# A change to a kernel

A Trainium2 kernel in raw Bass. Each change is traced through the code before it is run; then its result is given, and at the end why.

## The inputs

The reference program's inputs, by name, type and shape:

~~~text
L0_attn_x: float32 [8, 512, 256]
L0_attn_w_qkv: float32 [256, 768]
L0_attn_b_qkv: float32 [768]
L0_attn_w_out: float32 [256, 256]
L0_attn_b_out: float32 [256]
L0_ffn_wqkv: float32 [2, 256, 1536]
L0_ffn_q_scale: float32 [2, 64]
L0_ffn_k_scale: float32 [2, 64]
L0_ffn_wo: float32 [2, 512, 256]
L0_ffn_ln_g: float32 [2, 256]
L0_ffn_ln_b: float32 [2, 256]
L0_ffn_w1: float32 [2, 256, 1364]
L0_ffn_b1: float32 [2, 1364]
L0_ffn_w2: float32 [2, 682, 256]
L0_ffn_b2: float32 [2, 256]
~~~

## The kernel

This version passes the check below. Parts that the changes do not touch are left out, as marked.

~~~python
from contextlib import ExitStack
from dataclasses import dataclass
import numpy as np
import concourse.bass as bass
from concourse import mybir
F32 = mybir.dt.float32
F32R = mybir.dt.float32r
BF16 = mybir.dt.bfloat16
ALU = mybir.AluOpType
ACT = mybir.ActivationFunctionType
AX = mybir.AxisListType
P = 128
NEG = -1.0e30
MADE = 15
LN_EPS = 1e-5
NB, S, DM = 8, 512, 256
TB = S // P
KT = DM // P
AH, AD = 16, 16
HP = 4
AG = AH // HP
FH, FD = 8, 64
INNER = FH * FD
HID = 682
DEPTH = 2
def wait_apart(eng, K, sem, value):
    if not isinstance(value, int):
        value = eng.snap(eng.to_reg(value))
        eng.wait_ge(K["made"], MADE)
    eng.wait_ge(sem, value)
def constants(nc, ctx):
    sb = lambda name, shape, dt: ctx.enter_context(nc.sbuf_tensor(name, shape, dt))
    return {
        "half": sb("half", [P, TB], F32),
        "least": sb("least", [P, 2], F32),
        "ident": sb("ident", [P, P], F32),
        "identb": sb("identb", [P, P], BF16),
        "window": sb("window", [P, 2, P], BF16),
        "window_sw": sb("window_sw", [P, 2, P], BF16),
        "made": ctx.enter_context(nc.semaphore("const_made")),
    }
def make_constants(pool, k):
    made = k["made"]
    pool.memset(k["ident"][:, :], 0.0).then_inc(made, 1)
    pool.wait_ge(made, 1)
    pool.affine_select(out=k["ident"][:, :], in_=k["ident"][:, :], compare_op=ALU.not_equal, fill=1.0, base=0,
                       pattern=[[-1, P]], channel_multiplier=1).then_inc(made, 1)
    pool.memset(k["identb"][:, :], 0.0).then_inc(made, 1)
    pool.memset(k["window"][:, :, :], 0.0).then_inc(made, 1)
    pool.memset(k["window_sw"][:, :, :], 0.0).then_inc(made, 1)
    pool.wait_ge(made, 5)
    pool.affine_select(out=k["identb"][:, :], in_=k["identb"][:, :], compare_op=ALU.not_equal, fill=1.0, base=0,
                       pattern=[[-1, P]], channel_multiplier=1).then_inc(made, 1)
    for m, n, sign in ((k["window"], 1, -1), (k["window"], 0, 1)):
        pool.affine_select(out=m[:, n, :], in_=m[:, n, :], compare_op=ALU.is_ge, fill=NEG, base=0,
                           pattern=[[sign, P]], channel_multiplier=-sign).then_inc(made, 1)
    for at in (0, P // 2):
        pool.wait_ge(made, 8 + 4 * at // P)
        m = k["window_sw"][at:at + P // 2]
        pool.affine_select(out=m[:, 0, :], in_=m[:, 0, :], compare_op=ALU.is_ge, fill=NEG, base=at - P // 2,
                           pattern=[[1, P]], channel_multiplier=-1).then_inc(made, 1)
        pool.affine_select(out=m[:, 1, :], in_=m[:, 1, :], compare_op=ALU.is_ge, fill=NEG, base=P // 2 - at,
                           pattern=[[-1, P]], channel_multiplier=1).then_inc(made, 1)
    pool.wait_ge(made, 12)
    pool.memset(k["half"][:, :], -0.5).then_inc(made, 1)
    pool.memset(k["least"][:, 0:1], -1e-24).then_inc(made, 1)
    pool.memset(k["least"][:, 1:2], 1e-24).then_inc(made, 1)
    pool.wait_ge(made, MADE)
class Stage:
    def __init__(self, steps, ahead, opening, base, **engines):
        self.steps, self.ahead, self.opening, self.base, self.engines = steps, ahead, opening, base, engines
@dataclass
class Left:
    front: tuple
    maxima: tuple
    scores: tuple
    sums: tuple
    queries: tuple
    values: tuple = None
    tables: tuple = None
    rots: tuple = ()
def parse(text):
    return [(name, int(i)) for name, i in (s.rsplit(":", 1) for s in text.split())]
def follow(eng, engine, stages, joins):
    do = [stage.engines[engine](eng) for stage in stages]
    for name, i in stages[0].opening:
        do[0](name, i, 0)
    for n, stage in enumerate(stages):
        with eng.Fori(0, NB - 1) as it:
            for step in stage.steps:
                do[n](*step, it + (stage.base + 1) if step in stage.ahead else it + stage.base)
        for name, i in joins[n]:
            if name[0] == "+":
                do[n + 1](name[1:], i, stages[n + 1].base)
            else:
                do[n](name, i, stage.base + NB - 1)
class Banks:
    def __init__(self, nc, ctx):
        self.double = [ctx.enter_context(nc.psum_tensor(f"d{n}", [P, 2, S], F32)) for n in range(2)]
        self.single = [ctx.enter_context(nc.psum_tensor(f"b{n}", [P, S], F32)) for n in range(4)]
def shared(nc, ctx, prefix, table):
    def sem(name):
        if name not in table:
            table[name] = ctx.enter_context(nc.semaphore(prefix + name))
        return table[name]
    return sem
ROOM = 206400
PLACES = [
    dict(w=0, work=32768, xt=69632, Q=77888, K=98368, V=114752, rots=122944, xr=127040, negm=131136, mrow=135232,
         PT=140352, PS=156736, rr=162880, pick=166976, zt=172096, zh=180288, zl=188480, wo=196672),
    dict(w=131136, work=163968, xt=155712, Q=100416, K=0, V=16384, rots=200832, xr=94976, negm=40960, mrow=45056,
         PT=50688, PS=67072, rr=73216, pick=93696, zt=77312, zh=85504, zl=32768, wo=122944)]
class ZeroRows:
    def __init__(self, nc, ctx, rows):
        self.rows, self.tile = rows, ctx.enter_context(nc.sbuf_tensor("zero_row", [NB, DM // 4], F32))
        self.made, self.out = ctx.enter_context(nc.semaphore("zero_set")), ctx.enter_context(nc.semaphore("zero_out"))
    def set(self, dve):
        dve.memset(self.tile[:, :], 0.0).then_inc(self.made, 1)
    def store(self, sp):
        sp.wait_ge(self.made, 1)
# ... lines 121 to 125 left out
def first_attention(nc, ctx, K, at, banks, scr, w, xin, rows_out, zeros, ahead, x, w_qkv, b_qkv, w_out, b_out, dst):
    sb = lambda name, shape, dt=F32: ctx.enter_context(nc.sbuf_tensor("a_" + name, shape, dt))
    put = lambda offset, name, shape, dt=F32: at(offset, "a_" + name, shape, dt)
    sem = lambda name: ctx.enter_context(nc.semaphore("a_" + name))
    w_hi, w_lo = (t[:, 0:KT * 3 * DM].rearrange("p (k n) -> p k n", k=KT) for t in w)
    wo_hi, wo_lo = put(180288, "wo_hi", [P, AG, DM], F32R), put(184384, "wo_lo", [P, AG, DM], F32R)
    bqk = sb("bqk", [P, 4])
# ... lines 133 to 140 left out
    negm = sb("negm", [P, TB, AH])
    mrow = put(122944, "mrow", [HP, AG, S], F32R)
    QOFF = [0, 512, 896, 1152]
    PT = put(131136, "PT", [P, 2, HP, 1280])
    ahead_raw = [put(offset, f"ahead{k}", [P, 3 * INNER])[:, :] for k, offset in enumerate((40960, 69632))]
    room = PT[:, 0].rearrange("p h q -> p (h q)")
    w_raw = room[:, 0:KT * 3 * DM].rearrange("p (k n) -> p k n", k=KT)
    wo = room[:, KT * 3 * DM:KT * 3 * DM + AG * DM].rearrange("p (g n) -> p g n", g=AG)
    NC = S // 32
    ot, on = put(196672, "ot", [P, NC, 32]), put(198720, "on", [P, NC, 32], F32R)
    zn, rc = put(200768, "zn", [P, NC, AD]), sb("rc", [P, NC])
    ztf = put(201792, "ztf", [P, S])
    zt = put(172096, "zt", [P, AG, S], F32R)
    xr = put(188480, "xr", [P, TB, DM])
    y, out = put(192576, "y", [P, TB, DM]), rows_out
    st, mv = sb("st", [P, TB, 6]), sb("mv", [P, TB, 2])
    ve, rs, nb, half = sb("ve", [P, TB]), sb("rs", [P, TB]), sb("nb", [P, TB]), K["half"]
# ... lines 158 to 172 left out
    mx_full, max_done, sc_full, exp_done = sem("mx_full"), sem("max_done"), sem("sc_full"), sem("exp_done")
    y_full, y_done = sem("y_full"), sem("y_done")
    mt_full, mrow_done, masked = sem("mt_full"), sem("mrow_done"), sem("masked")
# ... lines 176 to 186 left out
    STEPS = parse("""
        f_x:0 f_xe:0 st:8 sm:27 sm:28 mt:2 st:9 xr:0 f_qe:0 f_qk:0 f_qe:1 f_load:0 st:10 sm:29 f_qk:1 sm:30
        f_qk:2 ms:2 sm:31 st:11 ms:3 z0:0 pv:0 f_qe:2 mt:3 st:12 f_qe:3 z1:0 f_qk:3 st:13 pv:1 f_sm:0 st:14
        f_sm:1 f_sm:2 st:15 f_sm:3 ms:4 st:16 z2:0 f_sm:4 f_sm:5 z0:1 st:17 ms:5 f_sm:6 st:18 f_sm:7 st:19
        f_sm:8 z1:1 st:20 f_load:1 f_sm:9 f_sm:10 st:21 f_sm:11 f_mt:0 f_load:2 st:22 f_sm:12 f_sm:13 ms:6
        f_sm:14 st:23 pv:2 z3:0 f_st:0 z2:1 z0:2 ms:7 f_load:3 z1:2 f_sm:15 z0:3 pv:3 z3:1 f_sm:16 z2:2 f_st:1
        f_v:0 f_ms:0 z1:3 f_st:2 z3:2 f_mt:1 z2:3 f_sm:17 f_v:1 f_sm:18 f_v:2 z3:3 f_st:3 f_sm:19 out:0
        f_sm:20 f_st:4 out:1 f_sm:21 f_st:5 out:2 out:3 f_st:6 f_ms:1 f_sm:22 f_sm:23 f_st:7 f_v:3 f_sm:24
        f_sm:25 f_sm:26 end:0""")
    FIRST = [s for s in STEPS if s[0][0] == "f"]
    OPENING = parse("""
        f_xe:0 f_x:0 f_qe:0 f_qk:0 f_qk:1 f_qk:2 f_qe:1 f_qk:3 f_qe:2 f_sm:0 f_sm:1 f_sm:2 f_load:0 f_sm:3
        f_sm:4 f_load:1 f_sm:5 f_sm:6 f_qe:3 f_sm:7 f_sm:8 f_sm:9 f_mt:0 f_sm:10 f_sm:11 f_load:2 f_sm:12
        f_v:0 f_st:0 f_load:3 f_sm:13 f_sm:14 f_sm:15 f_st:1 f_sm:16 f_st:2 f_ms:0 f_sm:17 f_sm:18 nw:0 f_st:3
        f_mt:1 f_st:4 f_sm:19 f_ms:1 f_sm:20 f_st:5 f_v:1 f_v:2 f_sm:21 f_sm:22 f_st:6 f_sm:23 f_sm:24 f_v:3
        f_sm:25 f_st:7 f_sm:26""")
    def sync(sp):
# ... lines 204 to 214 left out
        def do(name, i, b):
            if name == "f_x":
# ... lines 217 to 219 left out
            elif name == "f_qe":
# ... lines 221 to 241 left out
            elif name in ("mt", "f_mt"):
# ... lines 243 to 262 left out
    def gpsimd(pool):
# ... lines 264 to 266 left out
        pool.affine_select(out=tri[:, 0, :], in_=tri[:, 0, :], compare_op=ALU.is_ge, fill=NEG, base=0,
                           pattern=[[1, P]], channel_multiplier=-1).then_inc(tri_set, 1)
        for n, at in enumerate((0, ODD)):
            half_rows = tri[at:at + ODD, 1, :]
            pool.wait_ge(tri_set, 2 + n)
            pool.affine_select(out=half_rows, in_=half_rows, compare_op=ALU.is_ge, fill=NEG, base=at - ODD,
                               pattern=[[1, P]], channel_multiplier=-1).then_inc(tri_set, 1)
# ... lines 274 to 276 left out
        def do(name, i, b):
            if name == "xr":
                pool.wait_ge(y_done, b * TB)
                pool.dma_start(xr[:, :, :], x[b].rearrange("(t p) d -> p t d", p=P)).then_inc(xr_in, 16)
            elif name == "f_qe":
# ... lines 282 to 285 left out
            elif name in ("ms", "f_ms"):
                g, late = i // 2, i % 2
                wait_apart(pool, K, exp_done, 2 * (b * EU + GE * g + GE - 1 + late))
                for j in (2 * late, 2 * late + 1):
                    diag = PT[:, g % 2, :, QOFF[j]:QOFF[j] + P]
                    pool.affine_select(out=diag, in_=diag, compare_op=ALU.is_ge, fill=0.0, base=0,
                                       pattern=[[0, HP], [1, P]], channel_multiplier=-1).then_inc(masked, 1)
            elif name == "z1" and i < AG - 1:
                wait_apart(pool, K, norm, b * 8 + 2 * i + 2)
                pool.tensor_copy(on[:, :, 0:AD], zn[:, :, :]).then_inc(zn_split, 1)
                pool.wait_ge(zn_split, b * 8 + 2 * i + 1)
                pool.tensor_tensor(on[:, :, AD:2 * AD], zn[:, :, :], on[:, :, 0:AD], ALU.subtract)\
# ... lines 298 to 311 left out
    def scalar(act):
        nc.scalar.preload_act_table_set("natural_log_exp_and_others")
        def do(name, i, b):
            if name == "f_xe":
# ... lines 316 to 319 left out
                if isinstance(b, int):
                    act.wait_ge(K["made"], MADE)
# ... lines 322 to 325 left out
            elif name == "f_qe":
# ... lines 327 to 347 left out
            elif name in ("mt", "f_mt"):
# ... lines 349 to 351 left out
            elif name in ("st", "f_st"):
# ... lines 353 to 356 left out
                for hh in range(2):
                    act.wait_ge(sc_full, 2 * (b * EU + i) + hh + 1)
                    nc.scalar.activation(PT[:, p // PG % 2, 2 * (p % PG) + hh, QOFF[t]:QOFF[t] + nq],
                                         SC[hh][:, 0:nq], ACT.Exp, scale=AD ** -0.5).then_inc(exp_done, 1)
# ... lines 361 to 364 left out
    def vector(dve):
# ... lines 366 to 370 left out
        def do(name, i, b):
            if name == "f_xe":
# ... lines 373 to 383 left out
            elif name in ("sm", "f_sm"):
                p, q = i // TB, i % TB
                nk = P * (q + 1)
                if isinstance(b, int) and (name, i) == ("f_sm", 4):
# ... lines 388 to 393 left out
            elif name == "f_v":
# ... lines 395 to 399 left out
            elif name == "xr":
                dve.wait_ge(b_loaded, 64)
                dve.wait_ge(xr_in, b * 16 + 16)
                dve.tensor_tensor(xr[:, :, :], xr[:, :, :],
                                  bo[:, :].unsqueeze(1).to_broadcast([P, TB, DM]), ALU.add)\
# ... lines 405 to 412 left out
            elif name == "z1":
                dve.wait_ge(norm, b * 8 + 2 * i + 1)
                dve.wait_ge(z_turned, b * AG + i)
                dve.tensor_tensor(zn[:, :, :], ot[:, :, 0:AD],
                                  rc[:, :].unsqueeze(2).to_broadcast([P, NC, AD]), ALU.mult)\
                    .then_inc(norm, 1)
                if i == AG - 1:
                    dve.wait_ge(norm, b * 8 + 2 * i + 2)
                    dve.tensor_copy(on[:, :, 0:AD], zn[:, :, :]).then_inc(zn_split, 1)
                    dve.wait_ge(zn_split, b * 8 + 2 * i + 1)
                    dve.tensor_tensor(on[:, :, AD:2 * AD], zn[:, :, :], on[:, :, 0:AD], ALU.subtract)\
# ... lines 424 to 429 left out
            elif name == "out":
# ... lines 431 to 434 left out
                dve.tensor_tensor(y[:, i, :], Y_IN[i][:, 0:DM], xr[:, i, :], ALU.add)\
                    .then_inc(y_done, 1)
                dve.wait_ge(y_done, b * TB + i + 1)
                dve.bn_stats(st[:, i, :], y[:, i, :]).then_inc(stats, 1)
                if i == TB - 1:
                    for t in range(TB):
                        wait_apart(dve, K, stats, b * TB + t + 1)
                        m = dve.bn_aggr(mv[:, t, :], st[:, t, :])
# ... lines 443 to 446 left out
    def tensor(pe):
# ... lines 448 to 454 left out
        def do(name, i, b):
            if name == "f_x":
                pe.wait_ge(x_in, b * 16 + 16)
                for h in range(KT):
# ... lines 459 to 463 left out
                    if isinstance(b, int):
                        pe.wait_ge(K["made"], 2)
# ... lines 466 to 469 left out
            elif name == "f_qk":
# ... lines 471 to 486 left out
            elif name == "f_v":
# ... lines 488 to 505 left out
            elif name in ("sm", "f_sm"):
# ... lines 507 to 513 left out
                if i == 0:
                    pe.wait_ge(tri_set, 4)
                    pe.wait_ge(K["made"], MADE)
# ... lines 517 to 527 left out
            elif name in ("mt", "f_mt"):
# ... lines 529 to 550 left out
            elif name in ("st", "f_st"):
# ... lines 552 to 556 left out
                for hh in range(2):
                    rows = slice(ODD * hh, ODD * hh + ODD)
                    bank_wait(exp_done, b, EU, i, hh)
# ... lines 560 to 569 left out
            elif name == "pv":
                pe.wait_ge(masked, 4 * (b * AG + i + 1))
# ... lines 572 to 584 left out
                for j in range(TB):
                    for hh in range(HP):
                        m = pe.matmul(O_IN[i][32 * hh:32 * hh + 32, P * j:S], V[:, j, HP * i + hh, :],
                                      PT[:, i % 2, hh, QOFF[j]:QOFF[j] + S - P * j],
# ... lines 589 to 607 left out
    left = Left(front=(max_done, NB * MU), maxima=(max_done, NB * MU), scores=(y_done, NB * TB),
                sums=(exp_done, 2 * NB * EU), queries=(sc_full, 2 * NB * EU), values=(o_full, NB * AG),
                tables=(o_full, NB * AG), rots=((m_in[0], NB * 32), (m_in[1], NB * 32)))
    return Stage(STEPS, FIRST, OPENING, 0, sync=sync, gpsimd=gpsimd, scalar=scalar, vector=vector, tensor=tensor), left
class LocalWeights:
    def __init__(self, nc, ctx, lay, at, place, w, xin, x, wqkv, wo_w):
        sem = lambda name: ctx.enter_context(nc.semaphore(f"lw{lay}_" + name))
# ... lines 615 to 640 left out
            dve.tensor_tensor(self.w_lo[:, n, :], raw[n], self.w_hi[:, n, :], ALU.subtract).then_inc(self.lo_done, 1)
        else:
            dve.tensor_tensor(self.wo_lo[:, :, :], self.wo[:, :, :], self.wo_hi[:, :, :], ALU.subtract)\
                .then_inc(self.lo_done, 1)
def local_attention(nc, ctx, K, at, place, banks, sem, lay, before, own, ahead, rows_out, x, q_scale, k_scale, rot, dst):
    sb = lambda name, shape, dt=F32: ctx.enter_context(nc.sbuf_tensor(f"l{lay}_" + name, shape, dt))
    put = lambda spot, name, shape, dt=F32, off=0: at(place[spot] + off, f"l{lay}_" + name, shape, dt)
    w_hi, w_lo, wo_hi, wo_lo, xin, x_in = own.w_hi, own.w_lo, own.wo_hi, own.wo_lo, own.xin, own.x_in
    scales = sb("scales", [P, 2, FD])
    rots = put("rots", "rots", [P, 2, 2, TB, FD])
    xt_hi, xt_lo = (put("xt", f"xt{n}", [P, KT, S + 1], F32R, 4128 * n) for n in range(2))
    t1, t2 = put("work", "t1", [P, 2, 2, INNER]), put("work", "t2", [P, 2, 2, INNER], off=8192)
    qk = put("work", "qk", [P, TB, 2, INNER], off=16384)
    sq = put("work", "sq", [P, 2, INNER], off=32768)
    ss, inv, least = sb("ss", [P, 2, 2 * FH]), sb("inv", [P, 2, 2 * FH]), K["least"]
    QH, QL = (put("Q", f"Q{n}", [P, FH // 2, S + P], F32R, 10240 * n) for n in range(2))
    KH, KL = (put("K", f"K{n}", [P, FH // 2, S], F32R, 8192 * n) for n in range(2))
    LOW = 32
    negm = put("negm", "negm", [P, TB, 2, P])
    mrow = put("mrow", "mrow", [P, 2, S + P], F32R)
    pick = put("pick", "pick", [P, 2, P], F32R)
    V = put("V", "V", [P, TB, INNER])
    ones = put("pick", "ones", [P, FD], off=1024)
    PT = put("PT", "PT", [P, 2, 2, TB, 2 * P])
    PS = put("PS", "PS", [P, 2, 2, TB - 1, P])
    rr = put("rr", "rr", [P, 2, S])
    zt = put("zt", "zt", [P, INNER // P, S])
    zh, zl = put("zh", "zh", [P, INNER // P, S], F32R), put("zl", "zl", [P, INNER // P, S], F32R)
    xr, out = put("xr", "xr", [P, TB, DM]), rows_out
    FB = [banks.double[0][:, n, :] for n in range(2)]
    MX = [banks.double[1][:, n, :] for n in range(2)]
    SC = banks.single[0:2]
    OB, SB = banks.single[2:4]
    YB = [OB, SB]
    base, end = lay * NB, lay * NB + NB
    small = sem("small")
    q_set, negm_set, pick_zero, pick_set = sem("q_set"), sem("negm_set"), sem("pick_zero"), sem("pick_set")
    rots_in, rots_done = sem("rots_in"), sem("rots_done")
    front_full, hi_done = sem("front_full"), sem("hi_done")
    front_free, v_done = sem("front_free"), sem("v_done")
    sq_done, ss_raw = sem("sq_done"), sem("ss_raw")
    log_done, inv_done = sem("log_done"), sem("inv_done")
    summed, rotated = sem("summed"), sem("rotated")
    mx_full, max_done, sc_full, exp_done = sem("mx_full"), sem("max_done"), sem("sc_full"), sem("exp_done")
    ps_done, masked = sem("ps_done"), sem("masked")
    mt_full, mrow_done = sem("mt_full"), sem("mrow_done")
    o_full, ln_done, rr_done, z_done = sem("o_full"), sem("ln_done"), sem("rr_done"), sem("z_done")
    zh_done, zl_done = sem("zh_done"), sem("zl_done")
    y_full, y_done = sem("y_full"), sem("y_done")
    xr_in, stored = sem("xr_in"), ahead.ready
    NF, QK_AT, T_AT, V_AT = 22, 2, 10, 18
    FREED = V_AT
    PAIRS, UNITS = FH // 2, FH // 2 * TB // 2
    STEPS = parse("""
        f_x:0 f_xe:0 sm:4 st:0 f_qk:0 f_qe:0 f_qe:1 f_qk:1 st:1 ms:0 sm:5 ps:0 f_qk:2 f_iv:0 f_qe:2 st:2
        f_qe:3 f_qk:3 st:3 ms:1 ps:1 sm:6 f_iv:1 f_qe:4 f_qk:4 f_qk:5 sm:7 f_qe:5 z:0 f_iv:2 zn:0 pv:0 sv:0 f_qk:6
        f_qe:6 mt:1 f_qe:7 f_qk:7 st:4 f_iv:3 pv:1 st:5 ms:2 ps:2 z:1 sv:1 st:6 f_t:0 zn:1 pv:2 f_te:0 z:2 sv:2
        f_sm:0 f_te:1 f_t:1 zn:2 st:7 ms:3 ps:3 f_sm:1 f_t:2 zs:0 pv:3 f_te:2 f_sm:2 zs:1 zs:2 f_te:3 f_t:3 sv:3
        f_sm:3 z:3 xr:0 f_v:0 zn:3 zs:3 f_v:1 f_mt:0 f_v:2 out:0 out:1 out:2 f_v:3 out:3""")
    FIRST = [s for s in STEPS if s[0][0] == "f"]
    def sync(sp):
        def do(name, i, b):
            if name == "rl":
                sp.dma_start(scales[:, 0, :], q_scale.partition_broadcast(P)).then_inc(rots_in, 16)
                sp.dma_start(scales[:, 1, :], k_scale.partition_broadcast(P)).then_inc(rots_in, 16)
                for signal, count in before.rots:
                    sp.wait_ge(signal, count)
                for w in range(2):
                    for c in range(2):
                        sp.dma_start(rots[:, w, c, :, :], rot[w, c].rearrange("(t p) d -> p t d", p=P))\
                            .then_inc(rots_in, 16)
            elif name == "f_x":
                if not isinstance(b, int):
                    sp.wait_ge(front_full, (b - 1) * NF + 2)
                    sp.wait_ge(own.ready, 16 * NB - 16)
                    sp.wait_ge(own.last, 16)
                    sp.dma_start(xin[:, :, :], x[b - base].rearrange("(t p) d -> p t d", p=P)).then_inc(x_in, 16)
            elif name == "xr":
                sp.wait_ge(y_done, b * TB)
                sp.wait_ge(own.ready, 16 * NB - 16)
                sp.wait_ge(own.last, 16)
                sp.dma_start(xr[:, :, :], x[b - base].rearrange("(t p) d -> p t d", p=P)).then_inc(xr_in, 16)
            elif name == "nw":
                sp.wait_ge(front_full, end * NF)
                ahead.load(sp)
            elif name == "nx":
                sp.wait_ge(front_full, end * NF)
                sp.wait_ge(stored, 16)
                ahead.load_h(sp, 0)
            elif name == "out" and i == TB - 1 and isinstance(b, int):
                sp.wait_ge(y_done, end * TB)
                sp.dma_start(dst[NB - 1, 1:1 + S].rearrange("(t p) d -> p t d", p=P), out[:, :, :])\
                    .then_inc(ahead.last, 16)
        return do
    def gpsimd(pool):
        def do(name, i, b):
            if name == "edge":
                pool.wait_ge(own.lo_done, KT)
                pool.memset(xt_hi[:, 1, 0:1].bitcast(F32), 0.0).then_inc(small, 1)
                pool.memset(xt_lo[:, 1, 0:1].bitcast(F32), 0.0).then_inc(small, 1)
            elif name == "pick":
                pool.wait_ge(*before.tables)
                pool.memset(ones[:, :], 1.0).then_inc(pick_zero, 1)
                pool.memset(pick[:, :, :].bitcast(F32), 0.0).then_inc(pick_zero, 1)
                pool.wait_ge(pick_zero, 2 * lay + 2)
                for hh in range(2):
                    for pp in range(2):
                        r = FD * hh + LOW * pp
                        pool.memset(pick[r:r + 1, pp, :].bitcast(F32), 1.0).then_inc(pick_set, 1)
                pool.wait_ge(pick_set, 4 * lay + 4)
            elif name == "f_qe":
                w, par = i % 2, i // 2 % 2
                pool.wait_ge(front_free, b * FREED + QK_AT + i + 1)
                pool.tensor_tensor(t1[:, par, w, :], t1[:, par, w, :], t2[:, par, w, :], ALU.add)\
                    .then_inc(summed, 1)
            elif name == "f_iv":
                n, par = b * TB + i, i % 2
                pool.wait_ge(inv_done, n + 1)
                for w in range(2):
                    pool.wait_ge(summed, 2 * n + w + 1)
                    pool.tensor_tensor(qk[:, i, w, :].rearrange("p (h d) -> p h d", d=FD),
                                       t1[:, par, w, :].rearrange("p (h d) -> p h d", d=FD),
                                       inv[:, par, FH * w:FH * w + FH].unsqueeze(2)
                                       .to_broadcast([P, FH, FD]), ALU.mult).then_inc(rotated, 1)
            elif name == "ms":
                wait_apart(pool, K, exp_done, 2 * (b * UNITS + 2 * i + 2))
                for hh in range(2):
                    past = PT[:, i % 2, hh, 0:TB - 1, P:2 * P]
                    pool.affine_select(out=past, in_=past, compare_op=ALU.is_ge, fill=0.0, base=0,
                                       pattern=[[0, TB - 1], [-1, P]], channel_multiplier=1).then_inc(masked, 1)
            elif name == "ps":
                pool.wait_ge(masked, 2 * (b * PAIRS + i + 1))
                pool.wait_ge(o_full, b * PAIRS + max(i - 1, 0))
                pool.tensor_tensor(PS[:, i % 2], PT[:, i % 2, :, 1:TB, 0:P], PT[:, i % 2, :, 0:TB - 1, P:2 * P],
                                   ALU.add).then_inc(ps_done, 1)
            elif name == "zs":
                pool.wait_ge(zh_done, b * PAIRS + i + 1)
                pool.tensor_tensor(zl[:, i, :], zt[:, i, :], zh[:, i, :], ALU.subtract).then_inc(zl_done, 1)
            elif name == "out" and i == TB - 1 and not isinstance(b, int):
                pool.wait_ge(y_done, b * TB + TB)
                pool.dma_start(dst[b - base, 1:1 + S].rearrange("(t p) d -> p t d", p=P),
                               out[:, :, :]).then_inc(stored, 16)
            elif name == "nz":
                pool.wait_ge(front_full, end * NF)
                ahead.zero(pool)
            elif name == "nm":
                ahead.mix(pool)
        return do
    def scalar(act):
        def do(name, i, b):
            if name == "tab":
                nc.scalar.preload_act_table_set("natural_log_exp_and_others")
            elif name == "f_xe":
                if isinstance(b, int):
                    act.wait_ge(own.lo_done, KT)
                for h in range(KT):
                    act.wait_ge(front_full, b * NF + h + 1)
                    nc.scalar.activation(xt_hi[:, h, h:S + h], FB[h][:, :], ACT.Identity)\
                        .then_inc(hi_done, 1)
            elif name == "f_qe":
                w = i % 2
                act.wait_ge(front_full, b * NF + QK_AT + i + 1)
                if not (isinstance(b, int) and i < 2):
                    act.wait_ge(ss_raw, b * 8 + i - 1)
                nc.scalar.activation(sq[:, w, :], FB[w][:, :], ACT.Square).then_inc(sq_done, 1)
            elif name == "f_iv":
                n, par = b * TB + i, i % 2
                act.wait_ge(ss_raw, 2 * n + 2)
                if not (isinstance(b, int) and i < 2):
                    act.wait_ge(rotated, b * 8 + 2 * i - 2)
                nc.scalar.activation(inv[:, par, :], ss[:, par, :], ACT.Relu, bias=least[:, 0:1])\
                    .then_inc(log_done, 1)
                act.wait_ge(log_done, 2 * n + 1)
                nc.scalar.activation(inv[:, par, :], inv[:, par, :], ACT.Ln, bias=least[:, 1:2])\
                    .then_inc(log_done, 1)
                act.wait_ge(log_done, 2 * n + 2)
                nc.scalar.activation(inv[:, par, :], inv[:, par, :], ACT.Exp, scale=-0.5).then_inc(inv_done, 1)
            elif name == "f_v":
                if isinstance(b, int) and i == 0:
                    act.wait_ge(*before.values)
                act.wait_ge(front_full, b * NF + V_AT + i + 1)
                nc.scalar.activation(V[:, i, :], FB[i % 2][:, :], ACT.Identity).then_inc(v_done, 1)
            elif name == "f_te":
                if isinstance(b, int) and i == 0:
                    act.wait_ge(*before.queries)
# ... lines 826 to 828 left out
            elif name in ("mt", "f_mt"):
                act.wait_ge(mt_full, b * 2 + i + 1)
                nc.scalar.activation(mrow[:, i, 0:S], SB[:, :], ACT.Identity).then_inc(mrow_done, 1)
            elif name == "st":
# ... lines 833 to 835 left out
                for hh in range(2):
                    act.wait_ge(sc_full, 2 * (b * UNITS + i) + hh + 1)
                    nq = 4 * P if j == 0 else 3 * P
                    nc.scalar.activation(PT[:, p % 2, hh, j:j + 2, :].rearrange("p j q -> p (j q)")[:, 0:nq],
                                         SC[hh][:, 0:nq], ACT.Exp, scale=8.0).then_inc(exp_done, 1)
            elif name == "zs":
# ... lines 842 to 854 left out
    def vector(dve):
        H2 = FD // 2
        def rotary_factors():
            dve.wait_ge(rots_in, 96 * lay + 96)
            for w in range(2):
                sc = scales[:, w:w + 1, :].to_broadcast([P, TB, FD])
# ... lines 861 to 865 left out
                dve.tensor_tensor(rots[:, w, 1, :, H2:FD], rots[:, w, 1, :, H2:FD], sc[:, :, 0:H2],
                                  ALU.mult).then_inc(rots_done, 1)
            dve.wait_ge(rots_done, 6 * lay + 6)
        def do(name, i, b):
            if name == "rot":
                rotary_factors()
            elif name == "set":
                dve.wait_ge(*before.queries)
                dve.wait_ge(*before.values)
                dve.memset(negm[:, :, :, :], 0.0).then_inc(negm_set, 1)
                dve.memset(mrow[:, :, S:].bitcast(F32), 0.0).then_inc(q_set, 1)
                dve.memset(QH[:, :, S:].bitcast(F32), 0.0).then_inc(q_set, 1)
                dve.memset(QL[:, :, S:].bitcast(F32), 0.0).then_inc(q_set, 1)
            elif name == "f_xe":
                for h in range(KT):
                    dve.wait_ge(hi_done, b * 10 + h + 1)
                    dve.tensor_tensor(xt_lo[:, h, h:S + h], FB[h][:, :], xt_hi[:, h, h:S + h],
                                      ALU.subtract).then_inc(front_free, 1)
            elif name == "f_qe":
                blk, w, par = i // 2, i % 2, i // 2 % 2
                if not (isinstance(b, int) and blk < 2):
                    dve.wait_ge(rotated, b * 8 + 2 * blk - 2)
                f = FB[w][:, :].rearrange("p (h d) -> p h d", d=FD)
                a = t1[:, par, w, :].rearrange("p (h d) -> p h d", d=FD)
                c = t2[:, par, w, :].rearrange("p (h d) -> p h d", d=FD)
                cs = lambda k, lo, hi: rots[:, w, k, blk, lo:hi].unsqueeze(1)\
                    .to_broadcast([P, FH, hi - lo])
                dve.wait_ge(sq_done, b * 8 + i + 1)
                dve.tensor_reduce(ss[:, par, FH * w:FH * w + FH],
                                  sq[:, w, :].rearrange("p (h d) -> p h d", d=FD), AX.X, ALU.add)\
                    .then_inc(ss_raw, 1)
                dve.tensor_tensor(a, f, cs(0, 0, FD), ALU.mult)
                dve.tensor_tensor(c[:, :, 0:H2], f[:, :, H2:FD], cs(1, 0, H2), ALU.mult)
                dve.tensor_tensor(c[:, :, H2:FD], f[:, :, 0:H2], cs(1, H2, FD), ALU.mult)\
                    .then_inc(front_free, 1)
            elif name == "f_te":
                for w, (hi, lo) in enumerate(((QH, QL), (KH, KL))):
                    dve.wait_ge(hi_done, b * 10 + 3 + 2 * i + w)
                    dve.tensor_tensor(lo[:, i, 0:S], FB[w][:, :], hi[:, i, 0:S], ALU.subtract)\
                        .then_inc(front_free, 1)
            elif name in ("sm", "f_sm"):
                p, q = i // 2, 2 * (i % 2)
                dve.wait_ge(negm_set, lay + 1)
                wide = K["window"][:, :, :].rearrange("p b k -> p (b k)")
                for hh in range(2):
                    wait_apart(dve, K, mx_full, 2 * (b * UNITS + i) + hh + 1)
                    for t in range(2):
                        mask = wide if q + t else K["window"][:, 1, :]
                        o = MX[hh][:, 2 * P * t:2 * P * t + mask.shape[1]]
                        m = dve.tensor_tensor_reduce(out=o, in0=o, in1=mask, scale=-1.0, scalar=-NEG, op0=ALU.add,
                                                     op1=ALU.min,
                                                     accum_out=negm[:, q + t, p // 2,
                                                                    FD * hh + LOW * (p % 2):FD * hh + LOW * (p % 2) + 1])
                    m.then_inc(max_done, 1)
            elif name == "zn":
                dve.wait_ge(rr_done, b * PAIRS + i + 1)
                if i == 0:
                    dve.wait_ge(y_full, b * TB)
                dve.tensor_tensor(zt[:, i, :], OB[:, :], rr[:, i % 2, :], ALU.mult).then_inc(z_done, 1)
            elif name == "out":
                if i == 0:
                    dve.wait_ge(xr_in, b * 16 + 16)
                    dve.wait_ge(own.ready, 16 * NB - 16)
                    dve.wait_ge(own.last, 16)
                    dve.wait_ge(stored, (b - base) * 16)
                dve.wait_ge(y_full, b * TB + i + 1)
                dve.tensor_tensor(out[:, i, :], YB[i % 2][:, 0:DM], xr[:, i, :], ALU.add).then_inc(y_done, 1)
            elif name == "ns":
                ahead.low(dve, i)
        return do
    def tensor(pe):
        def split_mm(o, a_hi, a_lo, r_hi, r_lo, first, last):
            pe.matmul(o, a_hi, r_hi, start=first, stop=False)
            pe.matmul(o, a_lo, r_hi, start=False, stop=False)
            return pe.matmul(o, a_hi, r_lo, start=False, stop=last)
        def front_wait(b, n):
            if not (isinstance(b, int) and n < 2):
                pe.wait_ge(front_free, b * FREED + n - 1)
        def pass_wait(done, b, i):
            if isinstance(b, int) and b == 0 and i == 0:
                return
            pe.wait_ge(done, 2 * (b * UNITS + i))
        def do(name, i, b):
            if name == "banks":
                pe.wait_ge(*before.scores)
            elif name == "f_x":
                pe.wait_ge(x_in, (b - base) * 16 + 16)
                if isinstance(b, int):
                    pe.wait_ge(*before.front)
                for h in range(KT):
                    if not isinstance(b, int):
                        pe.wait_ge(v_done, b * TB + h - 1)
                    for t in range(TB):
                        m = pe.transpose(FB[h][:, P * t:P * t + P], xin[:, t, P * h:P * h + P],
                                         K["ident"][:, :])
                    m.then_inc(front_full, 1)
            elif name == "f_qk":
                w, tok = i % 2, slice(P * (i // 2), P * (i // 2) + P)
                pe.wait_ge(own.lo_done, KT)
                pe.wait_ge(small, 2 * lay + 2)
                if i == 0:
                    pe.wait_ge(front_free, b * FREED + 2)
                else:
                    front_wait(b, QK_AT + i)
                col = slice(INNER * w, INNER * w + INNER)
                for h in range(KT):
                    m = split_mm(FB[w][:, :], xt_hi[:, h, tok], xt_lo[:, h, tok], w_hi[:, h, col],
                                 w_lo[:, h, col], h == 0, h == KT - 1)
                m.then_inc(front_full, 1)
            elif name == "f_t":
# ... lines 976 to 982 left out
            elif name == "f_v":
# ... lines 984 to 992 left out
            elif name in ("sm", "f_sm"):
# ... lines 994 to 996 left out
                if name == "f_sm" and i == 0 and isinstance(b, int):
# ... lines 998 to 1008 left out
            elif name in ("mt", "f_mt"):
                pe.wait_ge(max_done, 2 * (b * UNITS + 4 * i + 4))
                pe.wait_ge(ln_done, b * PAIRS + i)
                if name == "f_mt" and not isinstance(b, int):
                    pe.wait_ge(y_done, (b - 1) * TB)
                elif name == "f_mt":
# ... lines 1015 to 1018 left out
            elif name == "st":
# ... lines 1020 to 1025 left out
                pass_wait(exp_done, b, i)
# ... lines 1027 to 1038 left out
                for n, table in enumerate((K["window"], K["window_sw"])):
                    for hh in range(2):
                        rows, at = slice(FD * hh, FD * hh + FD), FD * (hh ^ n)
                        m = pe.matmul(SC[hh][:, :].rearrange("p (t b q) -> p t b q", t=2, b=2)
                                      [:, :, 0, at:at + FD], table[rows, 1, :],
                                      K["identb"][rows, FD * hh:FD * hh + FD].unsqueeze(1)
                                      .to_broadcast([FD, 2, FD]), start=False, stop=True,
# ... lines 1046 to 1048 left out
            elif name == "pv":
                pe.wait_ge(masked, 2 * (b * PAIRS + i + 1))
# ... lines 1051 to 1053 left out
                for j in range(TB):
                    nq = P if j == TB - 1 else 2 * P
                    for hh in range(2):
                        h, rows = 2 * i + hh, slice(FD * hh, FD * hh + FD)
                        pe.matmul(OB[rows, P * j:P * j + nq], V[:, j, FD * h:FD * h + FD],
                                  PT[:, i % 2, hh, j, 0:nq], start=(j == 0), stop=(j == TB - 1),
                                  skip_group_check=True)
            elif name == "sv":
# ... lines 1062 to 1065 left out
                for hh in range(2):
                    rows = slice(FD * hh, FD * hh + FD)
                    pe.matmul(SB[rows, 0:P], ones[:, :], PT[:, i % 2, hh, 0, 0:P], start=True, stop=True,
# ... lines 1069 to 1087 left out
    left = Left(front=(v_done, end * TB), maxima=(max_done, 2 * end * UNITS), scores=(exp_done, 2 * end * UNITS),
                sums=(y_done, end * TB), queries=(sc_full, 2 * end * UNITS))
    return Stage(STEPS, FIRST, FIRST, base, sync=sync, gpsimd=gpsimd, scalar=scalar, vector=vector, tensor=tensor), left
class FeedForwardWeights:
    def __init__(self, nc, ctx, lay, at, place, w, h, x, ln_g, ln_b, w1_w, b1_w, w2_w, b2_w):
        sem = lambda name: ctx.enter_context(nc.semaphore(f"mw{lay}_" + name))
        sb = lambda name, shape: ctx.enter_context(nc.sbuf_tensor(f"mw{lay}_" + name, shape, F32))
# ... lines 1095 to 1108 left out
        self.b1 = sb("b1", [P, 2, self.NT])
        self.gam, self.bet = sb("gam", [P, KT]), sb("bet", [P, KT])
# ... lines 1111 to 1118 left out
    def load(self, sp):
# ... lines 1120 to 1127 left out
        sp.dma_start(self.w2[TAIL:TAIL + 1, NF, :], self.b2_w.unsqueeze(0)).then_inc(self.w2_loaded, 16)
# ... lines 1129 to 1131 left out
        for k in range(2):
            sp.dma_start(b1[:, k, 0:NF], self.b1_w[HID * k:HID * k + full].rearrange("(n p) -> p n", p=P),
                         allow_slow_non_contiguous=True).then_inc(self.loaded, 16)
            sp.dma_start(b1[AT * k:AT * k + TAIL, k, NF:NT], self.b1_w[HID * k + full:HID * k + HID].unsqueeze(1),
# ... lines 1136 to 1172 left out
def feed_forward(nc, ctx, K, at, place, raw_at, banks, sem, lay, before, own, ahead, rows_out, x, residual, dst):
    sb = lambda name, shape, dt=F32: ctx.enter_context(nc.sbuf_tensor(f"m{lay}_" + name, shape, dt))
    put = lambda spot, off, name, shape, dt=F32: at(place[spot] + off, f"m{lay}_" + name, shape, dt)
    last = residual is not None
    base, end = lay * NB, lay * NB + NB
# ... lines 1178 to 1183 left out
    st, mv = sb("st", [P, TB, 6]), sb("mv", [P, TB, 2])
    ve, rs, nb, half = sb("ve", [P, TB]), sb("rs", [P, TB]), sb("nb", [P, TB]), K["half"]
# ... lines 1186 to 1189 left out
    xr = put("work", 4096, "xr", [P, TB, DM])
    res = put("work", 8192, "res", [P, TB, DM])
    y, out = put("work", 12288, "y", [P, TB, DM]) if last else rows_out, rows_out
    st2, mv2 = sb("st2", [P, TB, 6]), sb("mv2", [P, TB, 2])
    ve2, rs2 = sb("ve2", [P, TB]), sb("rs2", [P, TB])
# ... lines 1195 to 1210 left out
    STEPS = parse("""
        f_n:0 w1:2 h:2 f_m:0 w2:0 w1:3 w2:1 w1:4 h:3 h:4 f_in:0 xr:0 f_t:0 w1:5 w2:2 h:5 w2:3 w2:4 f_te:0 w2:5
        y:0 f_w1:0 f_h:0 f_w1:1 fin:0 f_h:1""")
    FIRST = [s for s in STEPS if s[0] in ("f_n", "f_m", "f_in", "f_t", "f_te", "f_w1", "f_h")]
    def sync(sp):
        def do(name, i, b):
            if name == "f_in":
# ... lines 1218 to 1220 left out
                own.load_h(sp, b - base)
            elif name == "banks":
                sp.wait_ge(own.lo_done, KT + 3)
            elif name == "xr":
# ... lines 1225 to 1227 left out
                sp.dma_start(xr[:, :, :], x[b - base, 1:1 + S].rearrange("(t p) d -> p t d", p=P))\
                    .then_inc(xr_in, 16)
                if last:
                    sp.dma_start(res[:, :, :], residual[b - base, 1:1 + S]
# ... lines 1232 to 1252 left out
    def gpsimd(pool):
        def do(name, i, b):
# ... lines 1255 to 1269 left out
            elif name == "xr" and last:
                pool.wait_ge(xr_in, b * 16 + 16)
                pool.wait_ge(res_in, (b - base) * 16 + 16)
                pool.tensor_tensor(xr[:, :, :], xr[:, :, :], res[:, :, :], ALU.add).then_inc(res_done, 1)
            elif name == "y" and last:
                wait_apart(pool, K, var2_done, b - base + 1)
                pool.tensor_scalar(ve2[:, :], mv2[:, :, 1], LN_EPS, None, ALU.add).then_inc(rstd2_done, 1)
                pool.wait_ge(rstd2_done, 2 * (b - base) + 1)
                pool.tensor_tensor(rs2[:, :], ve2[:, :], half[:, :], ALU.pow).then_inc(rstd2_done, 1)
            elif name == "fin" and not isinstance(b, int):
                if last:
                    wait_apart(pool, K, out_done, (b - base) * TB + TB)
                else:
                    wait_apart(pool, K, y_done, b * TB + TB)
                pool.dma_start(dst[b - base].rearrange("(t p) d -> p t d", p=P),
# ... lines 1285 to 1288 left out
    def scalar(act):
        def do(name, i, b):
# ... lines 1291 to 1297 left out
            elif name == "f_te":
# ... lines 1299 to 1332 left out
    def vector(dve):
        def do(name, i, b):
            if name == "f_n":
                dve.wait_ge(h_in, (b - base) * 32 + 32)
                if not isinstance(b, int):
                    dve.wait_ge(rstd_done, b * 4)
                for t in range(TB):
                    dve.bn_stats(st[:, t, :], h[:, t, :]).then_inc(stats, 1)
                for t in range(TB):
                    wait_apart(dve, K, stats, b * TB + t + 1)
                    m = dve.bn_aggr(mv[:, t, :], st[:, t, :])
                m.then_inc(var_done, 1)
            elif name == "f_te":
# ... lines 1346 to 1368 left out
            elif name == "y":
                if not last:
# ... lines 1371 to 1373 left out
                    dve.wait_ge(stored, (b - base) * 16)
                else:
                    dve.wait_ge(res_done, b - base + 1)
                    dve.wait_ge(out_done, (b - base) * TB)
                for t in range(TB):
                    dve.wait_ge(w2_done, b * NT + NT)
                    dve.tensor_tensor(y[:, t, :], WB[t // 2][:, t % 2, :], xr[:, t, :], ALU.add)\
                        .then_inc(y_done, 1)
                if last:
# ... lines 1383 to 1385 left out
                    for t in range(TB):
                        wait_apart(dve, K, stats2, (b - base) * TB + t + 1)
                        m = dve.bn_aggr(mv2[:, t, :], st2[:, t, :])
                    m.then_inc(var2_done, 1)
            elif name == "fin" and last:
                dve.wait_ge(rstd2_done, 2 * (b - base) + 2)
                dve.wait_ge(own.ready, 16 * NB - 16)
                dve.wait_ge(own.last, 16)
                dve.wait_ge(stored, (b - base) * 16)
# ... lines 1395 to 1400 left out
    def tensor(pe):
# ... lines 1402 to 1405 left out
        def do(name, i, b):
            if name == "banks":
                pe.wait_ge(*before.sums)
            elif name == "f_t":
# ... lines 1410 to 1470 left out
    return Stage(STEPS, FIRST, (), base, sync=sync, gpsimd=gpsimd, scalar=scalar, vector=vector, tensor=tensor), left
def rotary():
# ... lines 1473 to 1477 left out
    base = (half + np.float32(0.4 * FD)) / np.float32(1.4 * FD)
    power = (t - np.float32(S // 2)) / np.float32(P // 2)
    scale = base[None, :].astype(np.float64) ** power[:, None].astype(np.float64)
# ... lines 1481 to 1483 left out
JOINS = [
    parse("""
        st:8 mt:2 sm:27 st:9 sm:28 sm:29 ms:2 ns:0 ns:1 st:10 pv:0 sm:30 +rl:0 st:11 st:12 ms:3 sm:31 st:13
        nx:0 z0:0 st:14 xr:0 z1:0 mt:3 +edge:0 st:15 +f_xe:0 ms:4 +f_x:0 z2:0 z0:1 st:16 +rot:0 pv:1 z1:1
        st:17 st:18 +f_qe:0 +f_qk:0 ms:5 st:19 z3:0 +f_qk:1 +f_qe:1 st:20 +f_iv:0 ms:6 +f_qe:2 ms:7 +f_qk:2
        z2:1 st:21 +f_qe:3 +f_qk:3 st:22 pv:2 z0:2 z1:2 +f_iv:1 st:23 +f_qe:4 +f_qk:4 +f_qe:5 z0:3 +f_qk:5
        z3:1 z2:2 +f_iv:2 pv:3 +f_qk:6 z1:3 +f_qk:7 +f_qe:6 z3:2 z2:3 +f_qe:7 out:0 +set:0 out:1 z3:3 out:2
        +f_iv:3 +f_te:0 +f_t:0 out:3 +f_te:1 +f_t:1 +f_sm:0 +f_t:2 +f_te:2 +f_sm:1 +pick:0 +f_t:3 end:0 nwo:0
        +f_te:3 +f_sm:2 +f_v:0 +f_v:1 +f_v:2 +f_sm:3 ns:2 +f_v:3 +banks:0 +f_mt:0"""),
    parse("""
        sm:4 nz:0 nx:0 st:0 xr:0 sm:5 +f_n:0 st:1 ms:0 ps:0 sm:6 st:2 sm:7 ns:0 pv:0 z:0 sv:0 st:3 ms:1 ps:1 nw:0 zn:0
        mt:1 st:4 pv:1 zs:0 ns:1 st:5 ms:2 nm:0 z:1 sv:1 ps:2 +f_m:0 st:6 zs:1 zn:1 pv:2 z:2 sv:2 zn:2 st:7 ms:3 ps:3
        +f_t:0 zs:2 +f_te:0 pv:3 z:3 zs:3 sv:3 zn:3 +f_w1:0 +set:0 out:0 out:1 out:2 out:3 ns:2 +f_h:0
        +banks:0 +nw:0 +f_w1:1 +f_h:1"""),
    parse("""
        +rot:0 ns:0 +rl:0 +edge:0 w1:2 nx:0 ns:1 h:2 w1:3 +f_xe:0 h:3 +f_x:0 w1:4 w1:5 +f_qk:0 +f_qk:1 h:4
        +f_qe:0 +tab:0 xr:0 +f_qe:1 +f_iv:0 +f_qe:2 +f_qe:3 fin:0 w2:0 +f_iv:1 +f_qe:4 +f_qe:5 +f_qk:2 +f_qk:3
        w2:1 +f_qk:4 +f_qk:5 +f_qk:6 +f_qk:7 +f_iv:2 +f_qe:6 w2:2 w2:3 +f_qe:7 h:5 w2:4 w2:5 +f_iv:3 +f_t:0
        +f_t:1 +set:0 +f_te:0 y:0 +f_sm:0 +f_te:1 +f_sm:1 +f_t:2 nwo:0 +f_te:2 +f_sm:2 +f_te:3 +pick:0
        +banks:0 +f_t:3 +f_sm:3 +f_v:0 +f_v:1 ns:2 +f_v:2 +f_v:3 +f_mt:0"""),
    parse("""
        nx:0 sm:4 st:0 +f_n:0 st:1 ms:0 sm:5 nz:0 ns:0 ps:0 pv:0 sm:6 st:2 sv:0 sm:7 z:0 st:3 ms:1 ps:1 mt:1 zs:0
        +f_m:0 pv:1 st:4 nm:0 st:5 ms:2 ps:2 zn:0 z:1 sv:1 st:6 pv:2 zn:1 zs:1 ns:1 sv:2 z:2 st:7 ms:3 ps:3 zn:2 +f_t:0 nw:0
        zs:2 +f_te:0 pv:3 sv:3 xr:0 z:3 zs:3 zn:3 +f_w1:0 out:0 out:1 out:2 out:3 +set:0 ns:2 +banks:0 +f_h:0
        +f_w1:1 +f_h:1"""),
    parse("""w1:2 h:2 w2:0 w1:3 w2:1 w1:4 h:3 h:4 xr:0 w1:5 w2:2 h:5 w2:3 w2:4 w2:5 y:0 fin:0"""),
# ... lines 1510 to 1513 left out
def program(nc, t, out):
# ... lines 1515 to 1519 left out
    with ExitStack() as ctx:
        K = constants(nc, ctx)
# ... lines 1522 to 1524 left out
        ctx.enter_context(nc.sbuf_tensor("room", [P, ROOM // 4], F32))
# ... lines 1526 to 1575 left out
~~~

## The check

Each version is built for the chip and then run in the instruction-level simulator with its race detector on. The run must end, and the outputs must be finite and agree with the reference within bounds. A version can fail by a data race, a semaphore race, a deadlock, NaN or inf, wrong values, a read of memory that it has not written, or a refusal by the build. The simulator fills memory that was never written with NaN and refuses most reads of bytes that still belong to an earlier tile.

## Change 1, to the kernel above

~~~diff
--- before.py
+++ after.py
@@ -11,7 +11,7 @@
 AX = mybir.AxisListType
 P = 128
 NEG = -1.0e30
-MADE = 15
+MADE = 17
 LN_EPS = 1e-5
 NB, S, DM = 8, 512, 256
 TB = S // P
@@ -37,6 +37,7 @@
         "identb": sb("identb", [P, P], BF16),
         "window": sb("window", [P, 2, P], BF16),
         "window_sw": sb("window_sw", [P, 2, P], BF16),
+        "keep": sb("keep", [P, P], F32),
         "made": ctx.enter_context(nc.semaphore("const_made")),
     }
 def make_constants(pool, k):
@@ -62,6 +63,10 @@
         pool.affine_select(out=m[:, 1, :], in_=m[:, 1, :], compare_op=ALU.is_ge, fill=NEG, base=P // 2 - at,
                            pattern=[[-1, P]], channel_multiplier=1).then_inc(made, 1)
     pool.wait_ge(made, 12)
+    pool.memset(k["keep"][:, :], -NEG).then_inc(made, 1)
+    pool.wait_ge(made, 13)
+    pool.affine_select(out=k["keep"][:, :], in_=k["keep"][:, :], compare_op=ALU.is_ge, fill=0.0, base=0,
+                       pattern=[[-1, P]], channel_multiplier=1).then_inc(made, 1)
     pool.memset(k["half"][:, :], -0.5).then_inc(made, 1)
     pool.memset(k["least"][:, 0:1], -1e-24).then_inc(made, 1)
     pool.memset(k["least"][:, 1:2], 1e-24).then_inc(made, 1)
@@ -762,12 +767,6 @@
                                        t1[:, par, w, :].rearrange("p (h d) -> p h d", d=FD),
                                        inv[:, par, FH * w:FH * w + FH].unsqueeze(2)
                                        .to_broadcast([P, FH, FD]), ALU.mult).then_inc(rotated, 1)
-            elif name == "ms":
-                wait_apart(pool, K, exp_done, 2 * (b * UNITS + 2 * i + 2))
-                for hh in range(2):
-                    past = PT[:, i % 2, hh, 0:TB - 1, P:2 * P]
-                    pool.affine_select(out=past, in_=past, compare_op=ALU.is_ge, fill=0.0, base=0,
-                                       pattern=[[0, TB - 1], [-1, P]], channel_multiplier=1).then_inc(masked, 1)
             elif name == "ps":
                 pool.wait_ge(masked, 2 * (b * PAIRS + i + 1))
                 pool.wait_ge(o_full, b * PAIRS + max(i - 1, 0))
@@ -917,6 +916,12 @@
                                                      accum_out=negm[:, q + t, p // 2,
                                                                     FD * hh + LOW * (p % 2):FD * hh + LOW * (p % 2) + 1])
                     m.then_inc(max_done, 1)
+            elif name == "ms":
+                dve.wait_ge(exp_done, 2 * (b * UNITS + 2 * i + 2))
+                for hh in range(2):
+                    past = PT[:, i % 2, hh, 0:TB - 1, P:2 * P]
+                    keep = K["keep"][:, :].unsqueeze(1).to_broadcast([P, TB - 1, P])
+                    dve.tensor_tensor(past, past, keep, ALU.min).then_inc(masked, 1)
             elif name == "zn":
                 dve.wait_ge(rr_done, b * PAIRS + i + 1)
                 if i == 0:
~~~

### Trace

1. The diff, hunk by hunk.
 - `MADE` goes from 15 to 17, the count for `K["made"]`.
 - `constants` gains `"keep"`, [128,128] F32, 512 B per partition.
 - `make_constants` gains a memset of 1e30, a wait for 13 and an `affine_select` on `keep`.
 - The local `gpsimd` loses its `ms` branch: `wait_apart` on `exp_done` and two `affine_select` on `PT`, each incrementing `masked`.
 - The local `vector` gains `ms`: a plain wait on `exp_done`, then two `tensor_tensor` min against `keep`, each incrementing `masked`.

2. The count of `made`. The ident memset and select give 2, three memsets give 5, the identb select 6, and two window selects 8. The loop waits for 8 and reaches 10, then waits for 10 (8 + 4*64//128) and reaches 12. The new memset makes 13, `pool.wait_ge(made, 13)` orders the select after it, and the select makes 14. `half` makes 15 and the two `least` memsets 16 and 17. 17 equals `MADE`.

3. Mask values. The old select kept elements where p - q >= 0 and filled 0.0 elsewhere. `keep` is built with `pattern=[[-1, P]], channel_multiplier=1`, so it is 1e30 for p >= q and 0.0 otherwise. `past` holds exponentials, which are not negative, so min leaves the kept ones and zeroes the rest. The mask is the same.

4. Operands. `past` is [128,3,128], and `keep` broadcasts to [128,3,128]. Both are fp32 in SBUF starting at partition 0, so the different-quadrant condition the Trainium skill gives for two SBUF inputs on VectorE is absent. The output names exactly the bytes of the first input, and fp32 `tensor_tensor` has no two-port mode, so no second port runs ahead. The two calls touch different `hh`.

5. Is `keep` ready at the first `ms`? The removed `wait_apart` carried a `made` wait for loop trips; the new wait does not. PE in the first attention runs `pe.wait_ge(K["made"], MADE)` long before local scores. The chain PE, `sc_full`, ACT, `exp_done`, DVE carries that order to `keep`. Closed.

6. Readers of `PT`. `ps` on GpSimd lost the earlier `exp_done` wait, but `pool.wait_ge(masked, 2 * (b * PAIRS + i + 1))` is met only by DVE instructions issued after the `exp_done` wait for 2*(b*8 + 2*i + 2), which covers both units of pair i. `pv` waits for the same count. The first attention's `masked` is a separate `a_` semaphore, so both local stages increment theirs only from DVE.

7. Space. `ROOM` is 206400 of about 212992 B, and `keep` takes 512. Several tensors are outside the room, and the total is not formed here.

8. Queue position is the new matter. DVE now stops at `ms:i` until ACT has finished `st:2i+1`, and everything later on DVE is held. Does anything that `st:2i+1` needs come later on DVE? In the loop `STEPS`:
 - `ms:0` needs `st:1`. PE before it has `sm:4 st:0 f_qk:0 f_qk:1`, with DVE partners `f_xe`, `f_qe:0` and `f_qe:1` ahead of `ms:0`.
 - `ms:1` needs `st:3`. `f_qk:3` waits `front_free` at b*18 + 4, which `f_xe` (2) and `f_qe:0`, `f_qe:1` supply.
 - `ms:2` needs `st:5`. PE first does `pv:1`, which overwrites `OB`, so `zn:0` must have read it; `zn:0` stands ahead of `ms:2`.
 - `ms:3` needs `st:7`. PE first does `pv:2`, needing `zn:1`; ACT first does `z:2`, needing `sv:2`. `zn:1` and `zn:2` precede `ms:3`, and `zs:0` follows it.
 The loop has no cycle in the printed order.

9. `JOINS[1]`, the last batch of the first local stage, reads `... st:3 ms:1 ps:1 nw:0 zn:0 mt:1 st:4 pv:1 zs:0 ns:1 st:5 ms:2 ... zn:1 pv:2 ... zn:2 st:7 ms:3`. `zn:0` lies before `ms:2`, and `zn:1`, `zn:2` before `ms:3`. `ns:0` precedes `ms:1`; the body of `low` is left out, so its waits are not judged.

10. `JOINS[3]`, the last batch of the second local stage (b = 15), reads `... z:0 st:3 ms:1 ps:1 mt:1 zs:0 +f_m:0 pv:1 st:4 nm:0 st:5 ms:2 ps:2 zn:0 z:1 sv:1 st:6 pv:2 zn:1 ...`. Here `zn:0` comes after `ms:2`. Per engine:
 - DVE: `ms:1`, then `ms:2`, then `zn:0`. `ms:2` waits for `exp_done` >= 2*(15*8 + 6) = 252. After `st:4` at most 250 can be there; `st:5` supplies 251 and 252.
 - ACT: `st:3`, `zs:0`, `st:4`, `st:5`. `zs:0` makes `zh` from `zt[:, 0]`; its body is left out, but `zt` is written only by `zn` on DVE (`dve.tensor_tensor(zt[:, i, :], OB[:, :], rr[:, i % 2, :], ALU.mult).then_inc(z_done, 1)`), and GpSimd's `zs` takes `zh` as the rounded `zt`.
 - PE: `pv:1`, `st:4`, `st:5`. `pv:1` writes the single bank `OB` with `start=(j == 0)`, and only `zn:0` takes pair 0 out of it.

11. Could the hidden bodies omit those waits? Lines 842-854 and 1051-1053 are not printed. Without the first, ACT would read `zt` unordered with DVE's write; without the second, PE would write `OB` unordered with DVE's read. The version before passed a race detector, so the orders exist there.

12. Did the old code avoid the cycle? Its `ms:2` sat on GpSimd, and DVE went from `sm:7` directly to `zn:0`, needing only `rr_done` from `z:0` and `sv:0`, both ahead of `zs:0` and `pv:1`. DVE released ACT and PE. Now `zn:0` is behind `ms:2`, `ms:2` is behind `st:5`, and `st:5` is behind `zs:0` on ACT and `pv:1` on PE, both of which need `zn:0`. The Trainium skill states that ScalarE and VectorE queues are strict FIFO and that matmuls start and complete in program order, so no queue steps around this.

13. Weighing. Constants, mask values, operands and visibility hold. The unformed space total is a small risk of a build refusal. The cycle in `JOINS[3]` depends on no timing: DVE would halt at `ms:2` of batch 15 with `exp_done` short of 252, closed through ACT and again through PE. The forecast is a deadlock.

Verdict before the run: it deadlocks (chance of passing: 4 in 100).

### Result

The version deadlocked.

~~~text
DeadlockException: Deadlock detected!
simulate(): machine quiescent with 13 timeline(s) still parked — deadlock:
  Core 0: ACT waits for DVE, DVE waits for ACT.
  The program has branches, so an instruction said to be still to come may never run.
  Core 0: ACT is stuck at I-3312 (Activation, kernel.py:844): l_z_done (Sem216) is 60 and must be >= 61. DVE I-5167 (TensorTensor, kernel.py:929) would add 1, but comes 3 instructions after I-5163, where DVE is stuck; 3 more instructions would add to it.
  Core 0: DVE is stuck at I-5163 (TensorTensor, kernel.py:924): l_exp_done (Sem208) is 248 and must be >= 252. ACT I-3320 (Activation, kernel.py:838) would add 1, but comes 6 instructions after I-
~~~

## Trying a fix

Step 10 found this cycle. ACT's `l_z_done` 60 of 61 is `zs:0` of batch 15 waiting for `zn:0`; DVE's `l_exp_done` 248 of 252 is `ms:2`, queued ahead of `zn:0`. The cut tail is unneeded. `zn:0` must precede `ms:2` in `JOINS[3]`.

~~~diff
--- before.py
+++ after.py
@@ -1509,5 +1509,5 @@
     parse("""
         nx:0 sm:4 st:0 +f_n:0 st:1 ms:0 sm:5 nz:0 ns:0 ps:0 pv:0 sm:6 st:2 sv:0 sm:7 z:0 st:3 ms:1 ps:1 mt:1 zs:0
-        +f_m:0 pv:1 st:4 nm:0 st:5 ms:2 ps:2 zn:0 z:1 sv:1 st:6 pv:2 zn:1 zs:1 ns:1 sv:2 z:2 st:7 ms:3 ps:3 zn:2 +f_t:0 nw:0
+        +f_m:0 pv:1 st:4 nm:0 st:5 zn:0 ms:2 ps:2 z:1 sv:1 st:6 pv:2 zn:1 zs:1 ns:1 sv:2 z:2 st:7 ms:3 ps:3 zn:2 +f_t:0 nw:0
         zs:2 +f_te:0 pv:3 sv:3 xr:0 z:3 zs:3 zn:3 +f_w1:0 out:0 out:1 out:2 out:3 +set:0 ns:2 +banks:0 +f_h:0
         +f_w1:1 +f_h:1"""),
~~~

`zn:0` needs pair 0's `rr_done`, which `z:0` gives before `st:3`, so it frees `zs:0` and `pv:1`, and `st:5` can then satisfy `ms:2`. `ms:3` already follows `zn:1`, which `zs:1` and `pv:2` need; `zs:2` and `pv:3` follow `st:7`. No count or space changes. The left-out `ns:1` and later steps could hide a second fault, which is unlikely. Chance of passing: 92 in 100.

The patched version passed the check.

The run confirms that the swap cures the deadlock: batch 15 runs to the end. The patched version was not run on a chip. Masking stays on DVE; `ms:2` in that batch now also follows `zn:0` and its wait on `rr_done`. The forecast's source for `rr_done`, and its needs of `zs:1` and `pv:2`, rest on left-out lines. The loop and `JOINS[1]` already had a working order.

## Why change 1 failed

The deciding rule comes from the code, which issues each engine's steps in list order, and from the Trainium skill, which calls the ScalarE and VectorE queues strict FIFO. In one in-order queue, a wait must not stand ahead of a step on which its own supply depends. Before the change, GpSimd held `ms`, so DVE reached `zn:0` with no wait on `st:5`.

A chip would hang too (not run): both waits lack increments that in-order engines can never issue.

The trace in hindsight. The forecast was right, and step 10 decided it. Step 12 is false in "needing only `rr_done`": for `i == 0`, `zn` also waits `dve.wait_ge(y_full, b * TB)`, here 60. That count belongs to earlier batches, so the conclusion stands.

The other counts hold on recounting: `made` 17, `exp_done` 252, `front_free` at b*18 + 4.

Step 10 took ACT's `zs` wait from a left-out body and step 11 inferred it; the message shows that wait on `z_done`. The second arm through PE, `pv:1` against `zn:0`, rests on left-out lines and is not named in the printed part of the message. The run reached the simulator, so step 7's space doubt is closed. The patched version keeps the `keep` table and the DVE masking and passes, which agrees with what steps 2, 3, 5 and 6 conclude; step 4's points about the VectorE ports and quadrants rest on the code and the Trainium skill, since nothing was run on a chip.

To carry over. When a step that waits on another engine moves to a new in-order queue, walk every loop and join list. Check that nothing the wait needs depends on a later step of that same queue, since one hand-ordered list can close a cycle that the others do not.
